# A change to a kernel

A Trainium2 kernel in raw Bass. Each change is traced through the code before it is run; then its result is given, and at the end why.

## The inputs

From the reference program:

~~~python
kernel_name = 'mk_gps_d2_gnn_r8_40cd40'
~~~

The reference program's inputs, by name, type and shape:

~~~text
x: float32 [1250, 512]
src: int32 [40000]
dst: int32 [40000]
edge_attr_8: float32 [40000, 8]
L0_gnn_Wq: float32 [512, 512]
L0_gnn_bq: float32 [512]
L0_gnn_Wk: float32 [512, 512]
L0_gnn_bk: float32 [512]
L0_gnn_Wv: float32 [512, 512]
L0_gnn_bv: float32 [512]
L0_gnn_Wo: float32 [512, 512]
L0_gnn_bo: float32 [512]
L0_gnn_ln_att_g: float32 [512]
L0_gnn_ln_att_b: float32 [512]
L0_gnn_ln_ff_g: float32 [512]
L0_gnn_ln_ff_b: float32 [512]
L0_gnn_W1: float32 [1024, 512]
L0_gnn_b1: float32 [1024]
L0_gnn_W2: float32 [512, 1024]
L0_gnn_b2: float32 [512]
L0_mix_Wq: float32 [512, 8, 64]
L0_mix_bq: float32 [8, 64]
L0_mix_Wk: float32 [512, 8, 64]
L0_mix_bk: float32 [8, 64]
L0_mix_Wv: float32 [512, 8, 64]
L0_mix_bv: float32 [8, 64]
L0_mix_Wo: float32 [8, 64, 512]
L0_mix_bo: float32 [512]
L0_mix_ln1_scale: float32 [512]
L0_mix_ln1_bias: float32 [512]
L0_mix_W1: float32 [512, 256]
L0_mix_b1: float32 [256]
L0_mix_W2: float32 [256, 512]
L0_mix_b2: float32 [512]
L0_mix_ln2_scale: float32 [512]
L0_mix_ln2_bias: float32 [512]
L0_ffn_ln_g: float32 [512]
L0_ffn_ln_b: float32 [512]
L0_ffn_Wq: float32 [512, 512]
L0_ffn_Wk: float32 [512, 512]
L0_ffn_Wv: float32 [512, 512]
L0_ffn_Wo: float32 [512, 512]
L0_ffn_qn_g: float32 [64]
L0_ffn_kn_g: float32 [64]
L0_ffn_gate_W: float32 [512, 8]
L0_ffn_gate_b: float32 [8]
L0_ffn_W1: float32 [8, 512, 256]
L0_ffn_b1: float32 [8, 256]
L0_ffn_W2: float32 [8, 256, 512]
L0_ffn_b2: float32 [8, 512]
L1_gnn_W_gcn: float32 [512, 512]
L1_gnn_b_gcn: float32 [512]
L1_gnn_W_dense: float32 [512, 512]
L1_gnn_b_dense: float32 [512]
L1_mix_w_qkv: float32 [1536, 512]
L1_mix_w_proj: float32 [512, 512]
L1_mix_b_proj: float32 [512]
L1_mix_w_q: float32 [8, 64]
L1_mix_w_k: float32 [8, 64]
L1_ffn_w_q: float32 [512, 512]
L1_ffn_keys: float32 [8, 256, 2, 32]
L1_ffn_weight_down_embed: float32 [8192, 512]
L1_ffn_weight_up_embed: float32 [8192, 512]
~~~

## The kernel

This version passes the check below. Parts that the changes do not touch are left out, as marked.

~~~python
from contextlib import ExitStack
import concourse.bass as bass
from concourse import mybir
ALU = mybir.AluOpType
ACT = mybir.ActivationFunctionType
AX_X = mybir.AxisListType.X
F32 = mybir.dt.float32
I32 = mybir.dt.int32
U32 = mybir.dt.uint32
BF16 = mybir.dt.bfloat16
NODES = 1250
TP = 125
TILES = NODES // TP
# ... lines 14 to 43 left out
def gps_two_layers(nc, d):
    ctx = ExitStack()
    with ctx:
# ... lines 47 to 207 left out
        def const_pool(pool):
# ... lines 209 to 219 left out
            own = later[0:EP, 0:EP]
            nc.gpsimd.affine_select(out=own, in_=own, compare_op=ALU.is_gt, fill=0.0, base=0,
# ... lines 222 to 305 left out
        def mark(dve, n):
# ... lines 307 to 310 left out
            def row(c, m):
                if c == 0:
                    return keyrow[(n + 1) % 2][1][0:EP, (UP - 1) * EP:UP * EP]
                half, at = divmod(c - 1, UP)
                return keyrow[n % 2][half][0:EP, at * EP:(at + m) * EP]
            for k in range(UP):
# ... lines 317 to 319 left out
                nc.vector.scalar_tensor_tensor(
                    out=in_even[k][0:EP, :], in0=row(2 * k, 1), scalar=key[0:EP, c:c + 1], in1=later[0:EP, 0:EP],
                    op0=ALU.is_equal, op1=ALU.mult, accum_out=repeats[0:EP, 2 * k:2 * k + 1])
                last = nc.vector.scalar_tensor_tensor(
                    out=odd_prev[k][0:EP, :], in0=row(2 * k, 1), scalar=key[0:EP, c + 1:c + 2],
# ... lines 325 to 332 left out
            for k in range(UP):
                nc.vector.scalar_tensor_tensor(
                    out=nexts[k][0:EP, :], in0=row(2 * k + 1, 2), scalar=key2[0:EP, k:k + 1], in1=later[0:EP, :],
# ... lines 336 to 470 left out
        def mix_dve(dve):
# ... lines 472 to 480 left out
            for t in range(TILES):
                for j, (row, b) in enumerate(((q_m, bq_m), (k_m, bk_m), (v_m, bv_m))):
# ... lines 483 to 486 left out
                    nc.vector.tensor_tensor(row[0:TP, :], bank(2 + n % 2)[0:TP, :], b[0:TP, :],
# ... lines 488 to 621 left out
        def mix_pe(pe):
# ... lines 623 to 670 left out
            def turn_row(t):
                pe.wait_ge(m_att, t + 1)
                if t >= 1:
                    pe.wait_ge(m_aT, t)
                transpose_tile(chunks(bank(4)[:, :], TP), row_m[0:TP, :]).then_inc(m_ta, 1)
            num_den(0)
            num_den(1)
            turn_row(0)
            for t in range(TILES):
# ... lines 680 to 685 left out
                if t + 1 < TILES:
                    turn_row(t + 1)
# ... lines 688 to 781 left out
        def gnn_dve(dve):
# ... lines 783 to 789 left out
            for t in range(TILES):
                for j, (row, b) in enumerate(((q_g[0:TP, :], bq_g), (k_g[0:TP, :], bk_g), (V_g[0:TP, t, :], bv_g))):
# ... lines 792 to 794 left out
                    nc.vector.tensor_tensor(row, bank(2 + j)[0:TP, :], b[0:TP, :], ALU.add).then_inc(g_ev, 1)
# ... lines 796 to 1349 left out
        def ffn_dve(dve):
# ... lines 1351 to 1362 left out
            for t in range(TILES):
                if t + 1 < TILES:
                    z(t + 1)
                for j, row in enumerate((Q_f[0:TP, t, :], K_f[0:TP, t, :], V_f[0:TP, t, :])):
                    dve.wait_ge(c_proj, 3 * t + j + 1)
                    nc.vector.tensor_copy(row, bank(2 + j)[0:TP, :]).then_inc(c_ev, 1)
# ... lines 1369 to 1382 left out
            for n in range(2 * TILES):
                t, which = divmod(n, 2)
                row = (Q_f, K_f)[which][0:TP, t, :].rearrange("p (h n) -> p h n", h=HEADS)
                nc.vector.tensor_tensor(row, row, sr[0:TP, n * HEADS:(n + 1) * HEADS].unsqueeze(2)
# ... lines 1387 to 1490 left out
        def causal_pool(pool):
# ... lines 1492 to 1494 left out
            own = future[0:TP, NODES - TP:NODES]
            nc.gpsimd.affine_select(out=own, in_=own, compare_op=ALU.is_ge, fill=NEG, base=0,
# ... lines 1497 to 1856 left out
        n_zT = sem("l1_zT_copied")
# ... lines 1858 to 1864 left out
        o_dve = sem("global_step_of_dve")
# ... lines 1866 to 1934 left out
        def l1_dve(dve):
# ... lines 1936 to 1955 left out
            for r in range(2):
# ... lines 1957 to 1959 left out
                nc.vector.tensor_scalar(st_n[0:8, 1:2], st_n[0:8, 0:1], -(DH ** -0.5), None,
                                        ALU.mult).then_inc(o_dve, 1)
                scale_h(next(fillers))
                dve.wait_ge(o_pe, at + 2)
                nc.vector.tensor_copy(wtok[0:TP, :], bank(5)[0:TP, 0:TILES * HEADS]).then_inc(o_dve, 1)
# ... lines 1965 to 1967 left out
                nc.vector.tensor_scalar(a8[0:8, :], bank(6)[0:8, :], st_n[0:8, 3:4], None, ALU.mult).then_inc(o_dve, 1)
                scale_h(next(fillers))
                dve.wait_ge(o_pe, at + 4)
                nc.vector.tensor_copy(aC, bank(7)[:, 0:32]).then_inc(o_dve, 1)
                dve.wait_ge(o_pe, at + 5)
                by_head = a8[0:8, :].rearrange("p (h n) -> p h n", h=HEADS)
                nc.vector.tensor_tensor(by_head, bank(6)[0:8, :].rearrange("p (h n) -> p h n", h=HEADS),
                                        by_head8 if r == 0 else blocks8, ALU.mult).then_inc(o_dve, 1)
                scale_h(next(fillers))
                dve.wait_ge(o_pe, at + 6)
                if r == 0:
                    nc.vector.tensor_copy(G_n, chunks(bank(7), HEADS)).then_inc(o_dve, 1)
                    dve.wait_ge(o_pe, 7)
                    nc.vector.tensor_copy(logit_w[1], chunks(bank(7), HEADS)).then_inc(o_dve, 1)
# ... lines 1982 to 1986 left out
                else:
# ... lines 1988 to 1990 left out
                    last.then_inc(o_dve, 1)
# ... lines 1992 to 1996 left out
            for m in range(KC):
                dve.wait_ge(o_pe, 14 + m)
                nc.vector.tensor_tensor(wM_n[:, m, :], bank(3 + m), wq_n[:, m, :], ALU.add).then_inc(o_dve, 1)
        def l1_act(act):
            ln_stats_act(act)
            for t in range(TILES):
                turned_row(act, t)
            ln_stats_act(act)
            for r in range(2):
                act.wait_ge(o_dve, 7 * r + 1)
# ... lines 2007 to 2009 left out
            for t in range(2):
                turned_row(act, TILES + t)
        def turn_row(pe, n):
            t = n % TILES
            if n >= 2:
                pe.wait_ge(n_zT, n - 1)
            if n < TILES:
                pe.wait_ge(s_xn, XN0 + t + 1)
            else:
                pe.wait_ge(n_xs, t + 2)
                pe.wait_ge(n_hs, TILES)
            transpose_tile(chunks(bank(n % 2), TP), XN[0:TP, t, :]).then_inc(n_tz, 1)
        def turned_row(act, n):
            act.wait_ge(n_tz, n + 1)
            t = n % TILES
            nc.scalar.activation(xnT[:, :, tok(t)], chunks(bank(n % 2), TP), ACT.Copy).then_inc(n_zT, 1)
        def l1_pe(pe):
            pe.wait_ge(s_wn, 16 * 9)
            def h(t):
                if t >= 2:
                    pe.wait_ge(n_hs, t - 1)
                project(bank(t % 2)[0:TP, :], xnT[:, :, tok(t)], wgd_n).then_inc(n_hd, 1)
            for t in range(TILES):
                turn_row(pe, t)
            pe.wait_ge(n_zT, TILES)
            fillers = iter(range(TILES))
            for r in range(2):
                at = 7 * r
                if r == 1:
                    pe.wait_ge(o_dve, 7)
                for j, (a, b) in enumerate(CH):
                    for k in range(KC):
                        last = nc.tensor.matmul(bank(2 + j)[0:8, 0:b - a], logit_w[r][:, k, :], xnT[:, k, a:b],
                                                start=(k == 0), stop=(k == KC - 1))
                last.then_inc(o_pe, 1)
                h(next(fillers))
                pe.wait_ge(o_act, r + 1)
                for t in range(TILES):
                    last = nc.tensor.transpose(bank(5)[0:TP, HEADS * t:HEADS * (t + 1)], wT_v[0:8, t, :], ident[0:8, 0:8])
                last.then_inc(o_pe, 1)
                pe.wait_ge(o_dve, at + 2)
                for t in range(TILES):
                    last = nc.tensor.matmul(bank(6)[0:8, :], wtok[0:TP, HEADS * t:HEADS * (t + 1)], XN[0:TP, t, :],
                                            start=(t == 0), stop=(t == TILES - 1))
                last.then_inc(o_pe, 1)
                h(next(fillers))
                pe.wait_ge(o_dve, at + 3)
                for k in range(KC):
                    last = nc.tensor.transpose(bank(7)[:, 8 * k:8 * k + 8], a8[0:8, k * 128:(k + 1) * 128], ident[0:8, 0:8])
                last.then_inc(o_pe, 1)
                pe.wait_ge(o_dve, at + 4)
                for k in range(KC):
                    last = nc.tensor.matmul(bank(6)[0:8, :], aC[:, 8 * k:8 * k + 8], (wq_n, wk_n)[r][:, k, :],
                                            start=(k == 0), stop=(k == KC - 1))
                last.then_inc(o_pe, 1)
                h(next(fillers))
                pe.wait_ge(o_dve, at + 5)
                for k in range(KC):
                    last = nc.tensor.transpose(bank(7)[:, 8 * k:8 * k + 8], a8[0:8, k * 128:(k + 1) * 128], ident[0:8, 0:8])
                last.then_inc(o_pe, 1)
                if r == 0:
                    pe.wait_ge(o_dve, 6)
                    for m in range(KC):
                        for k in range(KC):
                            last = nc.tensor.matmul(bank(7)[:, 8 * m:8 * m + 8], wkT_n[:, k, m * 128:(m + 1) * 128],
                                                    G_n[:, k, :], start=(k == 0), stop=(k == KC - 1))
                    last.then_inc(o_pe, 1)
                    h(next(fillers))
            for t in fillers:
                h(t)
            pe.wait_ge(o_dve, 13)
            for m in range(KC):
                for k in range(KC):
                    last = nc.tensor.matmul(bank(3 + m), wvT_n[:, k, m * 128:(m + 1) * 128], wp_n[:, k, :],
                                            start=(k == 0), stop=(k == KC - 1))
                last.then_inc(o_pe, 1)
            pe.wait_ge(n_xs, 1)
            neighbours(pe, 0)
            turn_row(pe, TILES)
            turn_row(pe, TILES + 1)
# ... lines 2090 to 2101 stand in the diff
            for k in range(KC):
                last = nc.tensor.matmul(tile_bank(n), xnT[:, k, tok(n)], wM_n[:, k, :],
                                        start=False, stop=(k == KC - 1))
            last.then_inc(n_tile, 1)
        def spread_extras(engine, t):
            extras = S_p[t % 2][0:TP, :].rearrange("p (h n) -> p h n", h=HEADS)[:, :, LOW:PAIR_CELLS]
            is_max = largest_p[t % 2][0:TP, :].rearrange("p (h b) -> p h b", b=TOPK)
            return engine.tensor_tensor(
                U_p[0:TP, :].rearrange("p (h a b) -> p h a b", h=HEADS, b=TOPK),
                extras.unsqueeze(3).to_broadcast([TP, HEADS, TOPK - TOP_ROWS, TOPK]),
                is_max.unsqueeze(2).to_broadcast([TP, HEADS, TOPK - TOP_ROWS, TOPK]), ALU.mult)
        def last_pool(pool):
            pool.wait_ge(s_stage, L1_STAGE)
            for w in keys_p:
                last = nc.gpsimd.memset(w, 0.0)
            last.then_inc(s_zeroed, 1)
            for t in range(TILES):
                pool.wait_ge(p_f, 3 * t + 1)
                if t >= 2:
                    pool.wait_ge(p_ws, t - 1)
                S, M = S_p[t % 2][0:TP, :], M_p[t % 2][0:TP, :]
                by_cell = S.rearrange("p (h n) -> p h n", h=HEADS)
                v0 = v0_p[t % 2][0:TP, :].rearrange("p (h a) -> p h a", a=TOPK)
                f0 = f0_p[t % 2][0:TP, :].rearrange("p (h b) -> p h b", b=TOPK)
                fmax = fmax_p[t % 2][0:TP, :].unsqueeze(2)
                if t == 0:
                    pool.wait_ge(n_tz, 2 * TILES)
                nc.gpsimd.tensor_tensor(
                    by_cell[:, :, 0:LOW].rearrange("p h (a b) -> p h a b", a=TOP_ROWS),
                    v0[:, :, 0:TOP_ROWS].unsqueeze(3).to_broadcast([TP, HEADS, TOP_ROWS, TOPK]),
                    f0.unsqueeze(2).to_broadcast([TP, HEADS, TOP_ROWS, TOPK]), ALU.add).then_inc(p_sp, 1)
                pool.wait_ge(p_f, 3 * t + 2)
                nc.gpsimd.tensor_tensor(by_cell[:, :, LOW:PAIR_CELLS], v0[:, :, TOP_ROWS:TOPK],
                                        fmax.to_broadcast([TP, HEADS, TOPK - TOP_ROWS]), ALU.add).then_inc(p_sp, 1)
                if t == TILES - 1:
                    break
                pool.wait_ge(p_e, 2 * t + 2)
                nc.gpsimd.tensor_tensor(S, S, M, ALU.mult).then_inc(p_w, 1)
                pool.wait_ge(p_w, 2 * t + 1)
                pool.wait_ge(p_f, 3 * t + 3)
                if t >= 1:
                    pool.wait_ge(p_ws, t)
                spread_extras(nc.gpsimd, t).then_inc(p_w, 1)
        def last_dve(dve):
            hs = range(HEADS)
            def sims(h):
                return bank(4 + h // 2)[0:TP, KEYS * (h % 2):KEYS * (h % 2 + 1)]
            def keys_left(h):
                return R_p[0:TP, KEYS * h:KEYS * (h + 1)]
            def cells(m, h):
                return m[0:TP, PAIR_CELLS * h:PAIR_CELLS * (h + 1)]
            def eight(m, h, a):
                return m[0:TP, TOPK * h + 8 * a:TOPK * h + 8 * a + 8]
            def by_head(m, n):
                return m[0:TP, :].rearrange("p (h n) -> p h n", n=n)
            def take_tile(t):
                dve.wait_ge(n_tile, t + 1)
                x, one = X[0:TP, t, :], slice(t, t + 1)
                nc.vector.scalar_tensor_tensor(out=x, in0=tile_bank(t), scalar=dinv[0:TP, one], in1=x,
                                               op0=ALU.mult, op1=ALU.add).then_inc(o_dve, 1)
                dve.wait_ge(o_dve, 18 + t)
                link(dve, gather_stats(X, t))
                link(dve, nc.vector.bn_aggr(mv[0:TP, t, :], bn6[0:TP, t, :]))
                steps["var"] += 1
                nc.vector.tensor_scalar(var_eps[0:TP, one], mv[0:TP, t, 1:2], 1e-5, None, ALU.add).then_inc(s_var, 1)
            def tile_norm(t):
                one = slice(t, t + 1)
                dve.wait_ge(s_var, steps["var"])
                dve.wait_ge(s_sd, steps["var"])
                link(dve, nc.vector.reciprocal(r0[0:TP, one], sd[0:TP, one]))
                link(dve, nc.vector.tensor_scalar(ra[0:TP, one], var_eps[0:TP, one], r0[0:TP, one], r0[0:TP, one],
                                                  ALU.mult, ALU.mult))
                link(dve, nc.vector.tensor_scalar(ra[0:TP, one], ra[0:TP, one], -0.5, 1.5, ALU.mult, ALU.add))
                link(dve, nc.vector.tensor_scalar(rstd[0:TP, one], ra[0:TP, one], r0[0:TP, one], None, ALU.mult))
                nc.vector.tensor_scalar(shift_n[0:TP, one], mv[0:TP, t, 0:1], rstd[0:TP, one], -1.0,
                                        ALU.mult, ALU.mult).then_inc(p_norm, 1)
            def largest_keys(t):
                for h in hs:
                    if h % 2 == 0:
                        dve.wait_ge(p_s, HEADS // 2 * t + h // 2 + 1)
                    last = nc.vector.max(eight(v0_p[t % 2], h, 0), sims(h))
                link(dve, last)
            def next_keys(t):
                for h in hs:
                    nc.vector.match_replace(keys_left(h), eight(v0_p[t % 2], h, 0), sims(h), TAKEN)
                    last = nc.vector.max_index(eight(i0_p[t % 2], h, 0).bitcast(U32), eight(v0_p[t % 2], h, 0), sims(h))
                last.then_inc(p_sr, 1)
                dve.wait_ge(p_sr, t + 1)
                for h in hs:
                    last = nc.vector.max(eight(v0_p[t % 2], h, 1), keys_left(h))
                link(dve, last)
                for h in hs:
                    last = nc.vector.max_index(eight(i0_p[t % 2], h, 1).bitcast(U32), eight(v0_p[t % 2], h, 1), keys_left(h))
                link(dve, last)
                nc.vector.tensor_copy(f0_p[t % 2][0:TP, :], i0_p[t % 2][0:TP, :].bitcast(U32)).then_inc(p_f, 1)
                dve.wait_ge(p_f, 3 * t + 1)
                nc.vector.tensor_reduce(fmax_p[t % 2][0:TP, :], by_head(f0_p[t % 2], TOPK), AX_X, ALU.max).then_inc(p_f, 1)
            def pairs(t):
                S, M, top = S_p[t % 2], M_p[t % 2], top_p[t % 2]
                dve.wait_ge(p_f, 3 * t + 2)
                nc.vector.tensor_tensor(by_head(largest_p[t % 2], TOPK), by_head(f0_p[t % 2], TOPK),
                                        fmax_p[t % 2][0:TP, :].unsqueeze(2).to_broadcast([TP, HEADS, TOPK]),
                                        ALU.is_equal).then_inc(p_f, 1)
                dve.wait_ge(p_sp, 2 * t + 2)
                for h in hs:
                    last = nc.vector.max(eight(top, h, 0), cells(S, h))
                link(dve, last)
                for h in hs:
                    last = nc.vector.match_replace(cells(M, h), eight(top, h, 0), cells(S, h), TAKEN)
                link(dve, last)
                if t >= 1:
                    weigh(t - 1)
                for h in hs:
                    last = nc.vector.max(eight(top, h, 1), cells(M, h))
                link(dve, last)
                for h in hs:
                    nc.vector.match_replace(cells(M, h), eight(top, h, 1), cells(M, h), TAKEN)
                largest = by_head(top, TOPK)[:, :, 0:1]
                nc.vector.tensor_scalar(nmax_p[t % 2][0:TP, :], largest[:, :, 0], -1.0, None, ALU.mult)
                nc.vector.tensor_tensor(by_head(shift_p[t % 2], TOPK), by_head(top, TOPK),
                                        largest.to_broadcast([TP, HEADS, TOPK]), ALU.subtract).then_inc(p_top, 1)
            def sums(t):
                dve.wait_ge(p_e, 2 * t + 1)
                link(dve, nc.vector.tensor_reduce(rsum_p[t % 2][0:TP, :], by_head(shift_p[t % 2], TOPK),
                                                  AX_X, ALU.add))
                link(dve, nc.vector.reciprocal(rsum_p[t % 2][0:TP, :], rsum_p[t % 2][0:TP, :]))
                nc.vector.tensor_scalar(mark_p[t % 2][0:TP, 0:HEADS], rsum_p[t % 2][0:TP, :], -1.0, None, ALU.mult)
                nc.vector.tensor_scalar(mark_p[t % 2][0:TP, HEADS:2 * HEADS], rsum_p[t % 2][0:TP, :], -MARK, None,
                                        ALU.mult).then_inc(p_top, 1)
            def weigh(t):
                dve.wait_ge(p_ws, t + 1)
                dve.wait_ge(p_g, t + 1)
                nc.vector.tensor_tensor(gw_p[0:TP, :], G_p[t % 4][0:TP, :], bank(3)[0:TP, 0:KEYS],
                                        ALU.mult).then_inc(p_gw, 1)
            def add(t):
                dve.wait_ge(p_o, t + 1)
                nc.vector.tensor_tensor(X[0:TP, t, :], bank(3)[0:TP, :], X[0:TP, t, :], ALU.add).then_inc(p_x, 1)
            take_tile(0)
            tile_norm(0)
            largest_keys(0)
            next_keys(0)
# ... lines 2243 to 2260 stand in the diff
            for half in range(2):
                dve.wait_ge(p_e, 2 * TILES + half)
                c = slice(HEADS // 2 * PAIR_CELLS * half, HEADS // 2 * PAIR_CELLS * (half + 1))
                nc.vector.tensor_tensor(S[0:TP, c], S[0:TP, c], M[0:TP, c], ALU.mult).then_inc(p_w, 1)
            dve.wait_ge(p_w, 2 * TILES)
            dve.wait_ge(p_ws, TILES - 1)
            spread_extras(nc.vector, TILES - 1).then_inc(p_w, 1)
            weigh(TILES - 1)
            add(TILES - 1)
        def last_act(act):
            bn_scale = 1.0 / (1.0 + 1e-5) ** 0.5
            def deviation(t):
                steps["sd"] += 1
                act.wait_ge(s_var, steps["sd"])
                nc.scalar.activation(sd[0:TP, t:t + 1], var_eps[0:TP, t:t + 1], ACT.Sqrt).then_inc(s_sd, 1)
            def prepare(t):
                act.wait_ge(p_tz, t + 1)
                if t >= 2:
                    act.wait_ge(p_q, t - 1)
                nc.scalar.activation(zT_p[t % 2], chunks(bank(0), TP), ACT.Copy).then_inc(p_zT, 1)
                act.wait_ge(p_q, t + 1)
                if t >= 2:
                    act.wait_ge(p_s, HEADS // 2 * (t - 1))
                nc.scalar.activation(qT_p[t % 2], chunks(bank(1), TP, 2), ACT.Copy, scale=bn_scale).then_inc(p_qT, 1)
                if t >= 4:
                    act.wait_ge(p_gw, t - 3)
                nc.scalar.activation(G_p[t % 4][0:TP, :], bank(1)[0:TP, KEYS:2 * KEYS], ACT.Gelu_apprx_tanh).then_inc(p_g, 1)
            def turned(t):
                act.wait_ge(p_tr, t + 1)
                nc.scalar.activation(gwT_p, chunks(bank(3), TP, 2), ACT.Copy).then_inc(p_rT, 1)
            def row(t):
                act.wait_ge(p_norm, t + 1)
                if t >= 2:
# ... lines 2294 to 2308 stand in the diff
                S, M, marks = S_p[t % 2], M_p[t % 2], mark_p[t % 2][0:TP, :]
                act.wait_ge(p_top, 2 * t + 1)
                nc.scalar.activation(shift_p[t % 2][0:TP, :], shift_p[t % 2][0:TP, :], ACT.Exp).then_inc(p_e, 1)
                for h in range(HEADS):
# ... lines 2313 to 2319 stand in the diff
                    c = slice(PAIR_CELLS * h, PAIR_CELLS * (h + 1))
                    last = nc.scalar.activation(M[0:TP, c], M[0:TP, c], ACT.Relu, scale=marks[:, HEADS + h:HEADS + h + 1],
                                                bias=marks[:, h:h + 1])
# ... lines 2323 to 2328 stand in the diff
                    prepare(t + 2)
            turned(TILES - 1)
        def last_pe(pe):
            pe.wait_ge(s_wp, 16 * HEADS)
# ... lines 2333 to 2339 stand in the diff
                transpose_tile(chunks(bank(0), TP), zr_p[t % 2][0:TP, :]).then_inc(p_tz, 1)
                pe.wait_ge(p_zT, t + 1)
                if t >= 1:
                    pe.wait_ge(p_g, t)
                for m in range(2):
                    for k in range(KC):
                        nc.tensor.matmul(bank(1)[:, m * TP:(m + 1) * TP], wq_p[:, k, m * 128:(m + 1) * 128],
                                         zT_p[t % 2][:, k, :], start=(k == 0), stop=(k == KC - 1))
                project(bank(1)[0:TP, KEYS:2 * KEYS], zT_p[t % 2], wqd_p, n=KEYS).then_inc(p_q, 1)
            def similarities(t):
                pe.wait_ge(p_qT, t + 1)
                if t >= 1:
                    pe.wait_ge(p_sr, t)
                for b in range(HEADS // 2):
                    nc.tensor.matmul(bank(4 + b)[0:TP, :], qT_p[t % 2][:, b // 2, :],
                                     keys_p[b // 2][:, 2 * KEYS * (b % 2):2 * KEYS * (b % 2 + 1)],
# ... lines 2356 to 2361 stand in the diff
                    nc.tensor.matmul(bank(3)[0:TP, 0:LOW], ident[0:TP, 0:TP],
                                     S_p[t % 2][0:TP, PAIR_CELLS * h:PAIR_CELLS * h + LOW],
                                     start=(h == 0), stop=(h == HEADS - 1))
                pe.wait_ge(p_w, 2 * t + 2 + (t == TILES - 1))
                for h in range(HEADS):
                    last = nc.tensor.matmul(bank(3)[0:TP, LOW:KEYS], ident[0:TP, 0:TP],
                                            U_p[0:TP, (KEYS - LOW) * h:(KEYS - LOW) * (h + 1)],
                                            start=(h == 0), stop=(h == HEADS - 1))
                last.then_inc(p_ws, 1)
            def out(t):
                pe.wait_ge(p_gw, t + 1)
                for k in range(2):
                    last = nc.tensor.transpose(bank(3)[:, k * TP:(k + 1) * TP], gw_p[0:TP, k * 128:(k + 1) * 128],
                                               ident[0:TP, 0:TP])
                last.then_inc(p_tr, 1)
                pe.wait_ge(p_rT, t + 1)
                project(bank(3)[0:TP, :], gwT_p, up_p, k=2).then_inc(p_o, 1)
# ... lines 2379 to 2394 stand in the diff
                    own(pe, t + 3)
                if t >= 1:
                    out(t - 1)
                if t + 2 < TILES:
                    prepare(t + 2)
                weights(t)
            out(TILES - 1)
        block = ctx.enter_context(nc.Block())
        @block.sync
        def _(sp):
            const_sp(sp)
            zero_table(sp)
            mix_sp(sp)
            gnn_w_sp(sp)
            gnn_sp(sp)
            att_sp(sp)
            ff_sp(sp)
            ffn_sp(sp)
            fold_sp(sp)
            expert_sp(sp)
            l1_sp(sp)
        @block.gpsimd
        def _(pool):
            const_pool(pool)
            edges_pool(pool)
            att_pool(pool)
            causal_pool(pool)
            last_pool(pool)
        @block.scalar
        def _(act):
            edges_act(act)
            mix_act(act)
            gnn_act(act)
            att_act(act)
            ff_act(act)
            ffn_act(act)
            causal_act(act)
            expert_act(act)
            l1_act(act)
            last_act(act)
        @block.vector
        def _(dve):
            edges_dve(dve)
            mix_dve(dve)
            gnn_dve(dve)
            att_dve(dve)
            ff_dve(dve)
            ffn_dve(dve)
            causal_dve(dve)
            expert_dve(dve)
            l1_dve(dve)
            last_dve(dve)
        @block.tensor
        def _(pe):
            edges_pe(pe)
            mix_pe(pe)
            gnn_pe(pe)
            att_pe(pe)
            ff_pe(pe)
            ffn_pe(pe)
            causal_pe(pe)
            expert_pe(pe)
            l1_pe(pe)
            last_pe(pe)
def scratch(nc, d):
    d["table"] = nc.dram_tensor("edge_table", (TABLE_ROWS, ROW), F32).ap()
    d["key_rows"] = nc.dram_tensor("key_rows", (EC + 1, EP), F32).ap()
    d["adj"] = nc.dram_tensor("adjacency", (NODES, NODES), F32).ap()
    d["wgd"] = nc.dram_tensor("gcn_dense_weights", (128, KC * C), F32).ap()
    d["aq"] = nc.dram_tensor("global_query_weights", (128, KC * HEADS), F32).ap()
    d["wqd"] = nc.dram_tensor("expert_down_weights", (128, KC * KEYS), F32).ap()
    d["l1_bias"] = nc.dram_tensor("l1_bias", (1, C), F32).ap()
def lay_out(a):
    import numpy as np
    def w4(w):
        k = w.shape[0] // 128
        return np.ascontiguousarray(w.reshape(k, 128, -1).transpose(1, 0, 2).reshape(128, -1))
    def row(v):
        return np.ascontiguousarray(v.reshape(1, -1))
    def col(v):
# ... lines 2475 to 2484 left out
    for n in ("bq", "bk", "bv", "bo", "b2"):
        o["L0_gnn_" + n] = row(a["L0_gnn_" + n])
# ... lines 2487 to 2493 left out
    for n in ("bq", "bk", "bv", "bo", "ln1_scale", "ln1_bias", "b2", "ln2_scale", "ln2_bias"):
        o["L0_mix_" + n] = row(a["L0_mix_" + n])
# ... lines 2496 to 2510 left out
    o["L1_mix_w_k"] = row(a["L1_mix_w_k"])
# ... lines 2512 to 2534 left out
~~~

## The check

Each version is built for the chip and then run in the instruction-level simulator with its race detector on. The run must end, and the outputs must be finite and agree with the reference within bounds. A version can fail by a data race, a semaphore race, a deadlock, NaN or inf, wrong values, a read of memory that it has not written, or a refusal by the build. The simulator fills memory that was never written with NaN and refuses most reads of bytes that still belong to an earlier tile.

## Change 1, to the kernel above

~~~diff
--- before.py
+++ after.py
@@ -2090,12 +2090,14 @@
             pe.wait_ge(o_dve, 17)
             pe.wait_ge(n_zT, TILES + 1)
             own(pe, 0)
+            for t in range(2, 6):
+                turn_row(pe, TILES + t)
         def tile_bank(n):
             return bank(3 if n == 2 else 2)[0:TP, :]
         def neighbours(pe, n):
             pe.wait_ge(n_hs, TILES)
             if n >= 1 and n != 2:
-                pe.wait_ge(o_dve, 17 + n)
+                pe.wait_ge(o_dve, 19 if n == 3 else 17 + n)
             for t in range(TILES):
                 nc.tensor.matmul(tile_bank(n), adj[t][:, tok(n)], H_n[0:TP, t, :], start=(t == 0), stop=False)
         def own(pe, n):
@@ -2243,18 +2245,18 @@
             take_tile(1)
             tile_norm(1)
             for t in range(TILES):
-                if t == 0:
-                    pairs(t)
-                if t + 2 < TILES:
+                if 1 <= t < TILES - 2:
                     take_tile(t + 2)
-                if t >= 1:
-                    pairs(t)
-                if t + 2 < TILES:
+                pairs(t)
+                if 1 <= t < TILES - 2:
                     tile_norm(t + 2)
                 sums(t)
                 if t + 1 < TILES:
                     largest_keys(t + 1)
                     next_keys(t + 1)
+                if t == 0:
+                    take_tile(2)
+                    tile_norm(2)
                 if t >= 1:
                     add(t - 1)
             S, M = S_p[(TILES - 1) % 2], M_p[(TILES - 1) % 2]
@@ -2294,15 +2296,17 @@
                     act.wait_ge(p_tz, t - 1)
                 nc.scalar.activation(zr_p[t % 2][0:TP, :], X[0:TP, t, :], ACT.Identity, scale=rstd[0:TP, t:t + 1],
                                      bias=shift_n[0:TP, t:t + 1]).then_inc(s_xn, 1)
+            for n in range(2, 6):
+                turned_row(act, TILES + n)
             for t in range(2):
                 deviation(t)
                 row(t)
                 prepare(t)
                 if t == 0:
-                    for n in range(2, TILES):
+                    for n in range(6, TILES):
                         turned_row(act, TILES + n)
             for t in range(TILES):
-                if t + 2 < TILES:
+                if 1 <= t < TILES - 2:
                     deviation(t + 2)
                 if t == TILES - 1:
                     turned(t - 1)
@@ -2313,7 +2317,7 @@
                     c = slice(PAIR_CELLS * h, PAIR_CELLS * (h + 1))
                     last = nc.scalar.activation(S[0:TP, c], S[0:TP, c], ACT.Exp, bias=nmax_p[t % 2][0:TP, h:h + 1])
                 act_link(act, last)
-                if t + 2 < TILES:
+                if 1 <= t < TILES - 2:
                     row(t + 2)
                 act.wait_ge(p_top, 2 * t + 2)
                 for h in range(HEADS):
@@ -2323,6 +2327,9 @@
                     if t == TILES - 1 and h == HEADS // 2 - 1:
                         last.then_inc(p_e, 1)
                 last.then_inc(p_e, 1)
+                if t == 0:
+                    deviation(2)
+                    row(2)
                 if 1 <= t < TILES - 1:
                     turned(t - 1)
                 if t + 2 < TILES:
@@ -2333,7 +2340,7 @@
             pe.wait_ge(s_wp2, 16 * 2)
             def prepare(t):
                 if t == 0:
-                    pe.wait_ge(n_zT, TILES + 2)
+                    pe.wait_ge(n_zT, TILES + 6)
                 if t >= 1:
                     pe.wait_ge(p_zT, t)
                 pe.wait_ge(s_xn, 2 * TILES + t + 1)
@@ -2356,6 +2363,8 @@
                                      start=True, stop=True).then_inc(p_s, 1)
             def weights(t):
                 pe.wait_ge(p_w, 2 * t + 1 + (t == TILES - 1))
+                if t == 0:
+                    pe.wait_ge(o_dve, 20)
                 if t >= 1:
                     pe.wait_ge(p_x, t)
                 for h in range(HEADS):
@@ -2379,16 +2388,17 @@
             prepare(0)
             similarities(0)
             pe.wait_ge(p_g, 1)
-            for n in range(2, TILES):
+            for n in range(6, TILES):
                 turn_row(pe, TILES + n)
             neighbours(pe, 1)
             own(pe, 1)
             neighbours(pe, 2)
-            own(pe, 2)
             pe.wait_ge(n_zT, 2 * TILES)
             prepare(1)
-            for t in range(TILES):
-                if t + 1 < TILES:
+            similarities(1)
+            own(pe, 2)
+            for t in range(TILES):
+                if 1 <= t < TILES - 1:
                     similarities(t + 1)
                 if t + 3 < TILES:
                     neighbours(pe, t + 3)
~~~

### Trace

1. The hunks in order:
   - `l1_pe` gains `turn_row` 12 to 15 after `own(pe, 0)`, using banks 0/1, `n_zT` and `n_tz`.
   - `neighbours` waits for `o_dve` 19 instead of 20 when n is 3 (bank 2).
   - `last_dve` moves `take_tile(2)` and `tile_norm(2)` to the end of trip 0; tiles 3 to 9 stay at trips 1 to 7.
   - `last_act` runs `turned_row` 12 to 15 first, leaving 16 to 19 after `prepare(0)`.
   - Its `deviation` and `row` for tiles 3 to 9 stay at trips 1 to 7, while tile 2 goes after the Relu group of trip 0.
   - PE `prepare(0)` waits for `n_zT` 16.
   - `weights(0)` gains a wait for `o_dve` 20 (bank 3).
   - `last_pe` turns rows 16 to 19, runs `similarities(1)` before the loop, and places `own(pe, 2)` after it.

2. Early turned rows. TILES is 10, so `turn_row(pe, TILES + t)` runs n = 12, 13, 14, 15 in banks 0, 1, 0, 1, waiting `n_zT` 11, 12, 13, 14. `l1_act` supplies 11 and 12 through rows 10 and 11. `last_act` supplies 13 to 16, each after `act.wait_ge(n_tz, n + 1)`. PE row 14 needs ACT row 12, which needs only PE row 12, so the chain advances. The `n_xs` waits are 4 to 7. Its increments are in lines left out of the l1 part; none stands in the last_* functions, whose lines are printed, so no producer of it was placed behind these rows by the move.

3. Does an early row overwrite `xnT` under an earlier reader? `turn_row` waits `pe.wait_ge(n_hs, TILES)`, so all ten `h(t)` projections have been consumed by then. The logit matmuls precede it on PE, and matmuls complete in program order by the Trainium skill's PSUM page. `own(pe, 0)` reads `tok(0)`, while the new copies write `tok(2)` to `tok(5)`. Closed.

4. Banks 0 and 1 at `prepare(0)`. Row 15 is the last early copy out of bank 1, and row 14 the last out of bank 0. ACT's completed rows number 16 at that point, exactly the new `pe.wait_ge(n_zT, TILES + 6)`. ACT runs `deviation(0)` and `row(0)` after those copies. `take_tile(0)` needs `n_tile` 1, which `own(pe, 0)` gave before the turned rows. No cycle.

5. Rows 16 to 19. PE has passed `p_zT` 1 within `prepare(0)`, `p_qT` 1 within `similarities(0)`, and `p_g` 1. Banks 0 and 1 are therefore read out before row 16 writes bank 0 and row 17 bank 1. Rows 18 and 19 wait 17 and 18. ACT runs the matching four after `prepare(0)`; `n_tz` reaches 20, which `pool.wait_ge(n_tz, 2 * TILES)` still expects before its first write of `S_p`.

6. `prepare(1)` waits `n_zT` 20, then `s_xn` 22. `row(1)` needs `p_norm` 2, from `tile_norm(1)`, after `take_tile(1)` with `n_tile` 2. `own(pe, 1)` precedes all of that on PE. DVE reaches `take_tile(1)` after `next_keys(0)`, which needs `p_s` 4 only. No dependency on `own(pe, 2)` appears.

7. `similarities(1)` before the loop: does it overwrite banks 4 to 7 while DVE reads the similarities of tile 0? It waits `p_sr` 1, which is on the last `max_index` that reads `sims(h)`. The later `max` reads `keys_left`, in `R_p`. DVE is strict FIFO by the same PSUM page, and the earlier readers stand in front of that increment. `p_qT` 2 comes from ACT `prepare(1)`, which needs `p_q` 2 from PE `prepare(1)`. Closed. In the loop, trips 1 to 8 give similarities 2 to 9, so none is lost or doubled.

8. The split accumulation of tile 2. `neighbours(pe, 2)` opens bank 3 with start at t = 0; `own(pe, 2)` continues with `start=False`. Between them PE writes banks 0, 1 and 4 to 7. A starting matmul clears written-bits only over its own bank and quadrants, by the PSUM page, so bank 3 keeps its bits. The preceding use of bank 3, `wM_n` m = 0, was read by DVE before `o_dve` 17. Tile 2's `xnT` columns were ready at `n_zT` 13, below 20.

9. `neighbours(pe, 3)` with 19. The counter is 17 before the tiles; `take_tile(0)` makes it 18, `take_tile(1)` 19, `take_tile(2)` 20. `tile_bank(3)` is bank 2, whose last occupant is tile 1, read at 19. Tile 2 is in bank 3. So 19 suffices. For n = 4 the wait is 21, which is tile 3's read of bank 2; for n = 9 it is 26, tile 8's. All these increments are DVE's, in order, so no other engine can meet the wait.

10. Bank 3 against `weights(0)`. Its matmuls restart the bank that `take_tile(2)` reads late. `pe.wait_ge(o_dve, 20)` orders that directly. Can it hang? `take_tile(2)` waits `n_tile` 3, from `own(pe, 2)` before the PE loop. DVE before it needs `p_sp` 2 (Pool), `p_e` 1 (ACT), and `p_s` 8 from `similarities(1)`, already issued. `weigh(0)` is in trip 1. No cycle.

11. ACT and DVE in trip 0. ACT needs `p_top` 1 and 2, both given before DVE's `take_tile(2)`, then signals `p_e` 2, then `deviation(2)` meets DVE's `s_var`, and `tile_norm(2)` meets `s_sd`. `row(2)` gives `s_xn` 23 for PE `prepare(2)`, and its `zr_p[0]` reuse waits `p_tz` 1. ACT `prepare(2)` needs `p_tz` 3 and `p_q` 3 from that. PE reaches it after `neighbours(3)` and `own(3)`, which need only 19. Counters `steps["var"]` and `steps["sd"]` still advance in tile order 0, 1, 2, 3.

12. Middle and last trips. Trip 1: DVE `take_tile(3)` needs `n_tile` 4, issued by PE in trip 0; PE `neighbours(4)` waits 21, given there. PE `out(0)` needs `weigh(0)`, which needs `weights(0)`, finished in PE trip 0. Trip 7 takes tile 9; trips 8 and 9 take none, on DVE and ACT alike. All ten tiles are taken and normalised once.

13. The riskiest new access is the late DVE read of bank 3 by `take_tile(2)` beside the restart in `weights(0)`; `pe.wait_ge(o_dve, 20)` closes it. The early bank 0/1 rows close through `n_zT` 16, and the relaxed 19 matches the bank alternation. Buffer overlays in omitted lines remain unprinted, but the last reads of XN, `xnT` and `H_n` keep their order. The forecast is a pass.

Verdict before the run: it passes the check (chance of passing: 90 in 100).

### Result

The version passed the check. It also gave the right result on a Trainium2 chip.

## Why change 1 passed

A near version deadlocked:

~~~text
DeadlockException: Deadlock detected!
simulate(): machine quiescent with 37 timeline(s) still parked — deadlock:
  core 0 I-19308: parked on SemWait { wait: SyncWait { sync_type: semaphore, id: 111, ant_name: Some("xn_ready"), wait_mode: sem_ge_imm, wait_value: Some(23), wait_reg: None }, receive_overhead_ns: 29 }
  core 0 I-2380: parked on SemWait { wait: SyncWait { sync_type: semaphore, id: 244, ant_name: Some("peer_exponentials_ready"), wait_mode: sem_ge_imm, wait_value: Some(2), wait_reg: None }, receive_overhead_ns: 35 }
[cut]
~~~

From that version to this one:

~~~diff
--- before.py
+++ after.py
@@ -2307,5 +2307,5 @@
                         turned_row(act, TILES + n)
             for t in range(TILES):
-                if t + 2 < TILES:
+                if 1 <= t < TILES - 2:
                     deviation(t + 2)
                 if t == TILES - 1:
@@ -2318,5 +2318,5 @@
                     last = nc.scalar.activation(S[0:TP, c], S[0:TP, c], ACT.Exp, bias=nmax_p[t % 2][0:TP, h:h + 1])
                 act_link(act, last)
-                if t + 2 < TILES:
+                if 1 <= t < TILES - 2:
                     row(t + 2)
                 act.wait_ge(p_top, 2 * t + 2)
@@ -2328,4 +2328,7 @@
                         last.then_inc(p_e, 1)
                 last.then_inc(p_e, 1)
+                if t == 0:
+                    deviation(2)
+                    row(2)
                 if 1 <= t < TILES - 1:
                     turned(t - 1)
~~~

The change delays DVE's `take_tile(2)` to the end of trip 0, so ACT must not ask for tile 2 before giving DVE what it needs to get there. `sums(0)` waits `dve.wait_ge(p_e, 2 * t + 1)`, that is `p_e` 1, before `take_tile(2)`. ACT gives `p_e` 1 at the `shift_p` Exp and 2 at the last Relu. The added `if t == 0:` with `deviation(2)` and `row(2)` stands after both.

In the near version ACT ran `deviation(2)` at the top of trip 0, ahead of that Exp. It waited on `s_var`, which only `take_tile(2)` raises to the count asked for, while DVE waited in `sums(0)`: a cycle. Nothing then gave `row(2)`.

The parked wait on `xn_ready` 23 is likely PE's `prepare(2)`, `2 * TILES + t + 1`; the one on `peer_exponentials_ready` 2 is likely Pool's `pool.wait_ge(p_e, 2 * t + 2)`. Both follow from the cycle; the ACT and DVE waits are not among the lines shown.

The rule comes from the code: a wait must not precede, on its own queue, an increment that its producer needs. The guard `1 <= t < TILES - 2` keeps `deviation` and `row` of tiles 3 to 9 in trips 1 to 7, where DVE takes those tiles at the top.

The trace in hindsight. The forecast was right. Step 11 decided it: ACT signals `p_e` 2 before `deviation(2)` meets `s_var`, so the cycle of the near version is absent.

Step 6 is false in "after next_keys(0), which needs p_s 4 only": the wait for `p_s` 4 stands in `largest_keys(0)`; `next_keys(0)` waits `p_sr` 1 and `p_f` 1, which DVE raises itself, and `tile_norm(0)` before it waits for ACT's `s_sd`. The step's conclusion, that nothing there needs `own(pe, 2)`, stands.

The other counts recompute, among them 16 turned rows, 19 for tile 3, 26 for tile 9 and `p_s` 8.

Step 13 ranked bank 3 riskiest; that order also follows from `prepare(2)`'s `s_xn` 23, since `row(2)` comes after `take_tile(2)`. The ACT order was the tighter point.

Step 2's `n_xs` producers and step 13's overlays rested on left-out lines; the pass settles them for this run.

To carry over. When a consumer loop's first trip is moved later on one engine, check that every partner engine asks for that tile only after issuing the increments that the moved producer waits for. Here ACT's `deviation(2)` had to follow the increment of `p_e` that `sums(0)` needs.
